# A change to a kernel

A Trainium2 kernel in Tile. Each change is traced through the code before it is run; then its result is given, and at the end why.

## The inputs

From the reference program:

~~~python
kernel_name = 'mk_conv_attn_hybrid_d2_conv_nchw256_76ff1d'
~~~

The reference program's inputs, by name, type and shape:

~~~text
x: float32 [2, 256, 56, 56]
L0_conv_w_qkv1: float32 [768, 256]
L0_conv_w_qkv2: float32 [768, 1, 3, 3]
L0_conv_rpb0: float32 [4, 13, 13]
L0_conv_rpb1: float32 [4, 13, 13]
L0_conv_w_proj: float32 [256, 256]
L1_attn_Wq: float32 [256, 256]
L1_attn_Wk: float32 [256, 256]
L1_attn_Wv: float32 [256, 256]
L1_attn_Wm: float32 [256, 256]
L1_attn_W1: float32 [512, 512]
L1_attn_W2: float32 [512, 256]
L1_attn_g1: float32 [256]
L1_attn_b1: float32 [256]
L1_attn_g2: float32 [256]
L1_attn_b2: float32 [256]
L1_ffn_Wr: float32 [256, 8]
L1_ffn_br: float32 [8]
L1_ffn_ln_g: float32 [8, 256]
L1_ffn_ln_b: float32 [8, 256]
L1_ffn_W1: float32 [8, 256, 1024]
L1_ffn_b1: float32 [8, 1024]
L1_ffn_W2: float32 [8, 1024, 256]
L1_ffn_b2: float32 [8, 256]
~~~

## The kernel

This version passes the check below. Parts that the changes do not touch are left out, as marked.

~~~python
from contextlib import ExitStack
import numpy as np
import concourse.bass as bass
import concourse.tile as tile
from concourse import mybir
from concourse.masks import make_identity
from concourse._compat import with_exitstack
F32 = mybir.dt.float32
AF = mybir.ActivationFunctionType
ALU = mybir.AluOpType
AX = mybir.AxisListType
PSUM = bass.MemoryType.PSUM
DRAM = bass.MemoryType.DRAM
P = 128
B, C, HH, WW = 2, 256, 56, 56
T = HH * WW
TT = 112
NT = T // TT
G = 448
NG = T // G
NH = 4
HD = 32
SCALE = HD**-0.5
NEG = -1e30
E = 8
FF = 1024
NJ = FF // P
def shape_constants():
    p = np.arange(P)
    g8 = ((p[:, None] // 8 == p[None] // 8) / 8.0).astype(np.float32)
    m32 = (p[:, None] // 32 == p[None] // 32).astype(np.float32)
    def col_mask(rows, n):
        c = np.tile(np.arange(n), rows)
        start = np.clip(c - 3, 0, n - 7)
        k = np.arange(n)[None]
        ok = (k >= start[:, None]) & (k < start[:, None] + 7)
        return np.where(ok, 0.0, NEG).astype(np.float32)
    def row_mask(rows, n):
        r = np.repeat(np.arange(rows), n)[:, None]
        j = np.arange(rows + 6)[None]
        return np.where((j >= r) & (j <= r + 6), 0.0, NEG).astype(np.float32)
    return {
        "c_g8": g8,
        "c_m32": m32,
        "c_cm0": col_mask(2, 56),
        "c_rm0": row_mask(2, 56),
        "c_cm1": col_mask(4, 28),
        "c_rm1": row_mask(4, 28),
        "c_iota": np.tile(np.arange(E, dtype=np.float32) - E, (TT, 1)),
    }
@with_exitstack
def hybrid_kernel(ctx: ExitStack, tc: tile.TileContext, a: dict, out: bass.AP):
    nc = tc.nc
    dram = ctx.enter_context(tc.tile_pool(name="dram", bufs=1, space=DRAM))
    const = ctx.enter_context(tc.tile_pool(name="const", bufs=1))
    tpool = ctx.enter_context(tc.tile_pool(name="tok", bufs=1))
    ident = const.tile([P, P], F32, name="ident")
    make_identity(nc, ident)
    mhalf = const.tile([P, 4], F32, name="mhalf")
    nc.vector.memset(mhalf, -0.5)
    t_sb = tpool.tile([TT, B * NT, C], F32, name="t_sb")
    def rstd_of(pool, var, eps, tag):
        n, m = var.shape
        r = pool.tile([n, m], F32, name=f"rs_{tag}", tag=f"rs_{tag}")
        nc.vector.tensor_scalar(r, var, eps, None, ALU.add)
        nc.gpsimd.tensor_tensor(r, r, mhalf[:n, :m], ALU.pow)
        return r
    def mean_var(pool, srcs, tag):
        n = len(srcs)
        st = pool.tile([TT, n, 6], F32, name=f"st_{tag}", tag=f"st_{tag}")
        mv = pool.tile([TT, n, 2], F32, name=f"mv_{tag}", tag=f"mv_{tag}")
        for i, s in enumerate(srcs):
            nc.vector.bn_stats(st[:, i, :], s)
            nc.vector.bn_aggr(mv[:, i, :], st[:, i, :])
        return mv
    def norm(out_, in_, mv, rstd, i):
        nc.vector.tensor_scalar(
            out_, in_, mv[:, i, 0:1], rstd[:, i : i + 1], ALU.subtract, ALU.mult
        )
    evac_n = [0]
    def evac(dst, src):
        evac_n[0] += 1
        if evac_n[0] % 2:
            nc.scalar.copy(dst, src)
        else:
            nc.vector.tensor_copy(dst, src)
    yd = [dram.tile([3 * C, T], F32, name=f"yd{b}") for b in range(B)]
    with ExitStack() as ph:
        wp = ph.enter_context(tc.tile_pool(name="p1w", bufs=1))
        xp = ph.enter_context(tc.tile_pool(name="p1x", bufs=2))
        yp = ph.enter_context(tc.tile_pool(name="p1y", bufs=2))
        cp = ph.enter_context(tc.tile_pool(name="p1c", bufs=3))
        sp = ph.enter_context(tc.tile_pool(name="p1s", bufs=2))
        ps_t = ph.enter_context(tc.tile_pool(name="p1pt", bufs=2, space=PSUM))
        ps_y = ph.enter_context(tc.tile_pool(name="p1py", bufs=3, space=PSUM))
        ps_c = ph.enter_context(tc.tile_pool(name="p1pc", bufs=2, space=PSUM))
        ps_g = ph.enter_context(tc.tile_pool(name="p1pg", bufs=1, space=PSUM))
        xv = a["x"].rearrange("b (ct p) h w -> b p ct (h w)", p=P)
        xs = []
        for b in range(B):
            x_sb = xp.tile([P, 2, T], F32, name="x_sb")
# ... lines 102 to 105 left out
        g8 = wp.tile([P, P], F32, name="g8")
        nc.sync.dma_start(g8, a["c_g8"])
        wq1 = wp.tile([P, 2, 3 * C], F32, name="wq1")
        nc.sync.dma_start(wq1, a["w_qkv1_t"].rearrange("(ct p) o -> p ct o", p=P))
        w2 = wp.tile([P, 6, 9], F32, name="w2")
# ... lines 111 to 115 left out
        for oc in on_pe:
            d = wp.tile([P, 9, P], F32, name=f"diag{oc}")
# ... lines 118 to 120 left out
        for b in range(B):
            x_sb = xs[b]
            st = sp.tile([P, 2, NG, 6], F32, name="st")
            mv = sp.tile([P, 2, 2], F32, name="mv")
# ... lines 125 to 128 left out
            gps = ps_g.tile([P, 4], F32, name="gps")
            gm = sp.tile([P, 2], F32, name="gm")
            nc.tensor.matmul(gps[:, 0:2], g8, mv[:, :, 0], start=True, stop=True)
            nc.vector.tensor_copy(gm, gps[:, 0:2])
            dv = sp.tile([P, 2], F32, name="dv")
# ... lines 134 to 138 left out
            for i in range(NT // 2):
                tp = ps_t.tile([TT, 2, C], F32, name="tp")
# ... lines 141 to 154 left out
            for oc in range(6):
                ypad = yp.tile([P, HH + 2, WW + 2], F32, name="ypad")
# ... lines 157 to 164 left out
                for g in range(NG):
                    py = ps_y.tile([P, G], F32, name="py")
# ... lines 167 to 178 left out
                for hf in range(2):
                    r0 = hf * HH // 2
                    yc = cp.tile([P, HH // 2, WW], F32, name="yc")
                    if oc in on_pe:
                        for g0, rows in ((0, 8), (8, 8), (16, 8), (24, 4)):
                            pc = ps_c.tile([P, 8, WW], F32, name="pc")
# ... lines 185 to 208 left out
    with ExitStack() as ph:
        bp = ph.enter_context(tc.tile_pool(name="p2b", bufs=1))
        kvp = ph.enter_context(tc.tile_pool(name="p2kv", bufs=2))
        op = ph.enter_context(tc.tile_pool(name="p2o", bufs=1))
        ldp = ph.enter_context(tc.tile_pool(name="p2l", bufs=2))
        qp = ph.enter_context(tc.tile_pool(name="p2q", bufs=2))
        ap_ = ph.enter_context(tc.tile_pool(name="p2a", bufs=4))
        sm = ph.enter_context(tc.tile_pool(name="p2s", bufs=4))
        ps_s = ph.enter_context(tc.tile_pool(name="p2ps", bufs=2, space=PSUM))
        ps_p = ph.enter_context(tc.tile_pool(name="p2pp", bufs=2, space=PSUM))
        ps_o = ph.enter_context(tc.tile_pool(name="p2po", bufs=1, space=PSUM))
        ps_m = ph.enter_context(tc.tile_pool(name="p2pm", bufs=1, space=PSUM))
        wpr = bp.tile([P, 2, C], F32, name="wpr")
        nc.sync.dma_start(wpr, a["w_proj_t"].rearrange("(s p) o -> p s o", p=P))
        bt, bi = [], []
        for s, (rows, n, nm, shift) in enumerate(((2, 56, 12, 1), (4, 28, 10, 3))):
            pitch = n + 12
            wide = n * (pitch + 1)
            row = ldp.tile([NH * 13, 13], F32, name=f"rrow{s}", bufs=1)
            nc.sync.dma_start(row, a[f"L0_conv_rpb{s}"].rearrange("h i j -> (h i) j"))
            pad = ldp.tile([NH * 13, n, pitch + 1], F32, name=f"rpad{s}", tag="rpad", bufs=1)
# ... lines 230 to 233 left out
            rp = dram.tile([NH * 13, wide], F32, name=f"rp{s}")
            nc.sync.dma_start(rp, pad.rearrange("p c x -> p (c x)"))
            cm = bp.tile([TT, n], F32, name=f"cm{s}")
            nc.sync.dma_start(cm, a[f"c_cm{s}"])
            rm = bp.tile([TT, rows + 6], F32, name=f"rm{s}")
            nc.sync.dma_start(rm, a[f"c_rm{s}"])
            tb = bp.tile([TT, NH, nm, n], F32, name=f"bt{s}")
# ... lines 241 to 252 left out
            ti = bp.tile([TT, NH, rows + 6, n], F32, name=f"bi{s}")
# ... lines 254 to 262 left out
        def attend(qT, kT, k0, nk, bias, chunks):
            po = ps_o.tile([P, TT], F32, name="po")
            for pr in range(2):
                s_ps = ps_s.tile([TT, 2, 512], F32, name="s_ps")
# ... lines 267 to 271 left out
                s_sb = ap_.tile([TT, 2, G], F32, name="s_sb")
                sv = s_sb[:, :, :nk]
                nc.vector.tensor_tensor(sv, s_ps[:, :, :nk], bias[:, 2 * pr : 2 * pr + 2, :], ALU.add)
                nmx = sm.tile([TT, 2], F32, name="nmx")
                nc.vector.tensor_reduce(nmx, sv, AX.X, ALU.max, negate=True)
                den = sm.tile([TT, 2], F32, name="den")
# ... lines 278 to 282 left out
                rden = sm.tile([TT, 2], F32, name="rden")
# ... lines 284 to 288 left out
                for j in range(2):
                    h = 2 * pr + j
                    hs = slice(HD * h, HD * (h + 1))
                    pt = ps_p.tile([TT, 4, TT], F32, name="pt")
                    pT = ap_.tile([TT, 4, TT], F32, name="pT")
# ... lines 294 to 308 left out
        for b in range(B):
            ytok = yd[b].rearrange("c t -> (c t)").rearrange("(n f) -> n f", f=3 * C)
            ysub = ytok.rearrange("(r pi c pj) f -> pi pj r c f", pi=2, pj=2, c=28)
            oT1 = op.tile([P, T], F32, name="oT1")
            oT1v = oT1.rearrange("p (r pi c pj) -> p pi pj r c", pi=2, pj=2, c=28)
            f = P
            v1 = kvp.tile([TT, 4, 8, P], F32, name="v1", tag="v")
            kT = kvp.tile([P, 4, 784], F32, name="kT1", tag="kT", bufs=1)
            for pi in range(2):
                for pj in range(2):
                    kk = 2 * pi + pj
                    y1 = ysub[pi, pj]
                    k_ld = ldp.tile([TT, 8, P], F32, name="k_ld")
                    q_ld = ldp.tile([TT, 7, P], F32, name="q_ld")
# ... lines 323 to 329 left out
                    pm = ps_m.tile([P, G], F32, name="pm")
# ... lines 331 to 333 left out
                    pm = ps_m.tile([P, G], F32, name="pm")
# ... lines 335 to 340 left out
                    qT = qp.tile([P, 7, TT], F32, name="qT1", tag="qT")
                    for j0, j1 in ((0, 4), (4, 7)):
                        pm = ps_m.tile([P, G], F32, name="pm")
# ... lines 344 to 373 left out
            v0 = kvp.tile([TT, 29, P], F32, name="v0", tag="v")
            kT = kvp.tile([P, T], F32, name="kT0", tag="kT", bufs=1)
# ... lines 376 to 379 left out
            for g in range(NG + 1):
                pm = ps_m.tile([P, G], F32, name="pm")
                k_ld = ldp.tile([TT, 8, P], F32, name="k_ld")
# ... lines 383 to 396 left out
            for i in range(NT):
                if i % 4 == 0:
                    q_ld = ldp.tile([TT, 7, P], F32, name="q_ld")
                    nc.sync.dma_start(q_ld[:, 0:4, :], qall[:, i : i + 4, 0:P])
                    pm = ps_m.tile([P, G], F32, name="pm")
                    for j in range(4):
                        nc.tensor.transpose(pm[:, j * TT : (j + 1) * TT], q_ld[:, j, :], ident[:TT, :TT])
                    qT = qp.tile([P, 7, TT], F32, name="qT0", tag="qT")
# ... lines 405 to 419 left out
                o0 = qp.tile([P, TT], F32, name="o0")
                nc.scalar.copy(o0, po)
                pj_ = ps_m.tile([TT, C], F32, name="pj", tag="pm")
                nc.tensor.matmul(pj_, oT1[:, i * TT : (i + 1) * TT], wpr[:, 1, :], start=True, stop=False)
                nc.tensor.matmul(pj_, o0, wpr[:, 0, :], start=False, stop=True)
                ti = t_sb[:, b * NT + i, :]
                nc.vector.tensor_tensor(ti, pj_, ti, ALU.add)
    w1p = ctx.enter_context(tc.tile_pool(name="moew1", bufs=2))
    xtp = ctx.enter_context(tc.tile_pool(name="xT", bufs=1))
    w_all_p = ctx.enter_context(tc.tile_pool(name="wall", bufs=1))
    xT = [xtp.tile([P, 2, T], F32, name=f"xT{b}") for b in range(B)]
    w_all = w_all_p.tile([TT, B * NT, E], F32, name="w_all")
    def load_w1(e):
        w1e = w1p.tile([P, 2, FF], F32, name="w1e")
        nc.sync.dma_start(w1e, a["L1_ffn_W1"][e].rearrange("(ct p) f -> p ct f", p=P))
        return w1e
    w1_next = load_w1(0)
    with ExitStack() as ph:
        wp = ph.enter_context(tc.tile_pool(name="p3w", bufs=1))
        wk = ph.enter_context(tc.tile_pool(name="p3k", bufs=2))
        big = ph.enter_context(tc.tile_pool(name="p3g", bufs=1))
        sm = ph.enter_context(tc.tile_pool(name="p3s", bufs=3))
        ps_b = ph.enter_context(tc.tile_pool(name="p3pb", bufs=4, space=PSUM))
        ps_2 = ph.enter_context(tc.tile_pool(name="p3p2", bufs=2, space=PSUM))
        ps_k = ph.enter_context(tc.tile_pool(name="p3pk", bufs=1, space=PSUM))
        def load(name, src, shape):
            w = wp.tile(shape, F32, name=name)
            nc.gpsimd.dma_start(w, src)
            return w
        def rows(name, n):
            return a[name].rearrange("(k p) o -> p k o", p=P)
        wkv = wp.tile([P, 2, 2 * C], F32, name="wkv")
        nc.gpsimd.dma_start(wkv[:, :, 0:C], rows("L1_attn_Wk", 2))
        nc.gpsimd.dma_start(wkv[:, :, C : 2 * C], rows("L1_attn_Wv", 2))
        wq = load("wq", rows("L1_attn_Wq", 2), [P, 2, C])
# ... lines 455 to 457 left out
        wr = load("wr", rows("L1_ffn_Wr", 2), [P, 2, E])
        m32 = load("m32", a["c_m32"], [P, P])
        iota = load("iota", a["c_iota"], [TT, E])
        b2e = load("b2e", a["L1_ffn_b2"], [E, C])
        g1b1 = wp.tile([P, 2, 2], F32, name="g1b1")
        with nc.allow_non_contiguous_dma(reason="512 values"):
# ... lines 464 to 469 left out
        brb = load("brb", a["L1_ffn_br"].partition_broadcast(TT), [TT, E])
        def elu1(dst, src, tag):
            m = wk.tile(list(src.shape), F32, name=f"elu_{tag}", tag=f"elu_{tag}")
            nc.vector.tensor_scalar(m, src, 0.0, None, ALU.min)
            nc.scalar.activation(m, m, AF.Exp)
            nc.vector.scalar_tensor_tensor(dst, src, 0.0, m, ALU.max, ALU.add)
        def transpose_tile(pts, k, src):
            for ct in range(2):
                nc.tensor.transpose(
                    pts[ct][:, k * TT : (k + 1) * TT], src[:, ct * P : (ct + 1) * P], ident[:TT, :TT]
                )
        def bc(x, n):
            return x.unsqueeze(2).to_broadcast([x.shape[0], x.shape[1], n])
        def top_two(lg, wout):
            mx = sm.tile([TT, 4], F32, name="mx")
            p = sm.tile([TT, 4, E], F32, name="prob")
            iob = iota.unsqueeze(1).to_broadcast([TT, 4, E])
            nc.vector.tensor_tensor(p, lg, brb.unsqueeze(1).to_broadcast([TT, 4, E]), ALU.add)
            nc.vector.tensor_reduce(mx, p, AX.X, ALU.max)
            nc.vector.tensor_tensor(p, p, bc(mx, E), ALU.subtract)
            nc.scalar.activation(p, p, AF.Exp)
            ms, ohs = [], []
            for k in range(2):
                m = sm.tile([TT, 4], F32, name=f"m{k}")
                oh = sm.tile([TT, 4, E], F32, name=f"oh{k}")
                ix = sm.tile([TT, 4], F32, name=f"ix{k}")
                nc.vector.tensor_reduce(m, p, AX.X, ALU.max)
                nc.vector.tensor_tensor(oh, p, bc(m, E), ALU.is_equal)
                nc.vector.tensor_tensor(oh, oh, iob, ALU.mult)
                nc.vector.tensor_reduce(ix, oh, AX.X, ALU.min)
                nc.vector.tensor_tensor(oh, iob, bc(ix, E), ALU.is_equal)
                if k == 0:
                    nc.vector.scalar_tensor_tensor(p, oh, -4.0, p, ALU.mult, ALU.add)
                ms.append(m)
                ohs.append(oh)
            r = sm.tile([TT, 4], F32, name="rsum")
            nc.vector.tensor_tensor(r, ms[0], ms[1], ALU.add)
            nc.vector.reciprocal(r, r)
            for k in range(2):
                nc.vector.tensor_tensor(ms[k], ms[k], r, ALU.mult)
                nc.vector.tensor_tensor(ohs[k], ohs[k], bc(ms[k], E), ALU.mult)
            nc.vector.tensor_tensor(wout, ohs[0], ohs[1], ALU.add)
        for b in range(B):
            kvps = [ps_k.tile([P, P + 1], F32, name=f"kvps{hg}") for hg in range(2)]
            for g in range(NG):
                n0 = b * NT + 4 * g
                tiles = [t_sb[:, n0 + k, :] for k in range(4)]
                mv = mean_var(sm, tiles, "t")
                rs = rstd_of(sm, mv[:, :, 1], 1e-5, "t")
                xt = wk.tile([TT, 4, C], F32, name="xt")
                pts = [ps_b.tile([P, G], F32, name="pts", tag="pb") for _ in range(2)]
# ... lines 521 to 526 left out
                for ct in range(2):
                    evac(xT[b][:, ct, g * G : (g + 1) * G], pts[ct])
                for k in range(4):
                    i = 4 * g + k
                    kv = ps_b.tile([TT, 2 * C], F32, name="kv", tag="pb")
                    for ct in range(2):
                        nc.tensor.matmul(
                            kv, xT[b][:, ct, i * TT : (i + 1) * TT], wkv[:, ct, :],
                            start=(ct == 0), stop=(ct == 1),
                        )
                    ks = wk.tile([TT, C], F32, name="ks")
                    elu1(ks, kv[:, 0:C], "k")
                    vs = wk.tile([TT, 2, P + 1], F32, name="vs")
# ... lines 540 to 547 left out
            for hg in range(2):
                kvm = wk.tile([P, P], F32, name=f"kvm{hg}")
                nc.vector.scalar_tensor_tensor(kvm, kvps[hg][:, 0:P], 1.0 / T, m32, ALU.mult, ALU.mult)
                kcol = sm.tile([P, 1], F32, name=f"kcol{hg}")
                nc.vector.tensor_copy(kcol, kvps[hg][:, P : P + 1])
                ksm = wk.tile([P, P], F32, name=f"ksm{hg}")
# ... lines 554 to 556 left out
            def attend_merge(g):
                cols = slice(g * G, (g + 1) * G)
                qT = big.tile([P, 2, G], F32, name="qTl")
                msgT = big.tile([P, 2, G], F32, name="msgT")
                for oc in range(2):
                    pq = ps_b.tile([P, G], F32, name="pq", tag="pb")
                    for ct in range(2):
                        nc.tensor.matmul(
                            pq, wq[:, ct, oc * P : (oc + 1) * P], xT[b][:, ct, cols],
# ... lines 566 to 568 left out
                for hg in range(2):
                    pn = ps_b.tile([P, G], F32, name="pn", tag="pb")
                    pd = ps_b.tile([P, G], F32, name="pd", tag="pb")
                    nc.tensor.matmul(pd, ksb[hg], qT[:, hg, :], start=True, stop=True)
                    nc.tensor.matmul(pn, kvb[hg], qT[:, hg, :], start=True, stop=True)
                    z = wk.tile([P, G], F32, name="z")
# ... lines 575 to 577 left out
                pts = [ps_b.tile([P, G], F32, name="pts", tag="pb") for _ in range(2)]
                for pr in range(2):
                    pm = ps_2.tile([TT, 2, C], F32, name="pm2")
# ... lines 581 to 589 left out
                    mn = wk.tile([TT, 2, C], F32, name="mn")
# ... lines 591 to 593 left out
                m2T = big.tile([P, 2, G], F32, name="m2T", bufs=2)
# ... lines 595 to 599 left out
            def feed_forward(g, m2T):
                cols = slice(g * G, (g + 1) * G)
                n0 = b * NT + 4 * g
                hT = big.tile([P, 4, G], F32, name="hTl")
                for oc in range(4):
                    p1 = ps_b.tile([P, G], F32, name="p1", tag="pb")
                    for k in range(4):
                        rhs = xT[b][:, k, cols] if k < 2 else m2T[:, k - 2, :]
                        nc.tensor.matmul(
                            p1, fw1[:, k, oc * P : (oc + 1) * P], rhs, start=(k == 0), stop=(k == 3)
                        )
                    nc.scalar.activation(hT[:, oc, :], p1, AF.Relu)
                for pr in range(2):
                    pm = ps_2.tile([TT, 2, C], F32, name="pm2")
# ... lines 614 to 622 left out
                    mn = wk.tile([TT, 2, C], F32, name="mn")
# ... lines 624 to 627 left out
                    nc.gpsimd.tensor_tensor(mn, mn, b2.unsqueeze(1).to_broadcast([TT, 2, C]), ALU.add)
                    nc.gpsimd.tensor_tensor(tt, tt, mn, ALU.add)
            def route(g):
                cols = slice(g * G, (g + 1) * G)
                n0 = b * NT + 4 * g
                tiles = [t_sb[:, n0 + k, :] for k in range(4)]
                mv = mean_var(sm, tiles, "t")
                rs = rstd_of(sm, mv[:, :, 1], 1e-5, "t")
                xt = wk.tile([TT, 4, C], F32, name="xt")
                pts = [ps_b.tile([P, G], F32, name="pts", tag="pb") for _ in range(2)]
                for k in range(4):
                    norm(xt[:, k, :], tiles[k], mv, rs, k)
                    transpose_tile(pts, k, xt[:, k, :])
                x2T = big.tile([P, 2, G], F32, name="x2T")
                for ct in range(2):
                    evac(x2T[:, ct, :], pts[ct])
                mv = mean_var(sm, [xt[:, k, :] for k in range(4)], "t")
                rs = rstd_of(sm, mv[:, :, 1], 1e-5, "t")
                pts = [ps_b.tile([P, G], F32, name="pts", tag="pb") for _ in range(2)]
                for k in range(4):
                    norm(xt[:, k, :], xt[:, k, :], mv, rs, k)
                    transpose_tile(pts, k, xt[:, k, :])
                for ct in range(2):
                    evac(xT[b][:, ct, cols], pts[ct])
                pl = ps_2.tile([TT, 4, E], F32, name="pl", tag="pm2")
                for k in range(4):
                    for ct in range(2):
                        nc.tensor.matmul(
                            pl[:, k, :], x2T[:, ct, k * TT : (k + 1) * TT], wr[:, ct, :],
                            start=(ct == 0), stop=(ct == 1),
                        )
                wg = w_all[:, n0 : n0 + 4, :]
                top_two(pl, wg)
                pw = ps_2.tile([E, 4, TT], F32, name="pw", tag="pm2")
                for k in range(4):
                    nc.tensor.transpose(pw[:, k, :], w_all[:, n0 + k, :], ident[:TT, :TT])
                wT = sm.tile([E, 4, TT], F32, name="wT", bufs=2)
                nc.scalar.copy(wT, pw)
                for pr in range(2):
                    pm = ps_2.tile([TT, 2, C], F32, name="pm2")
                    for k in range(2):
                        nc.tensor.matmul(pm[:, k, :], wT[:, 2 * pr + k, :], b2e, start=True, stop=True)
                    tt = t_sb[:, n0 + 2 * pr : n0 + 2 * pr + 2, :]
                    nc.vector.tensor_tensor(tt, pm, tt, ALU.add)
# ... lines 672 to 679 left out
    with ExitStack() as ph:
        wp = ph.enter_context(tc.tile_pool(name="p4w", bufs=1))
        w2p = ph.enter_context(tc.tile_pool(name="p4w2", bufs=2))
        xp = ph.enter_context(tc.tile_pool(name="p4x", bufs=2))
        hp = ph.enter_context(tc.tile_pool(name="p4h", bufs=2))
        ps_h = ph.enter_context(tc.tile_pool(name="p4ph", bufs=4, space=PSUM))
        ps_y = ph.enter_context(tc.tile_pool(name="p4py", bufs=2, space=PSUM))
        ps_t = ph.enter_context(tc.tile_pool(name="p4pt", bufs=2, space=PSUM))
        lg = wp.tile([P, 2, E], F32, name="lg")
        nc.sync.dma_start(lg, a["ln_g_t"].rearrange("(ct p) e -> p ct e", p=P))
        lb = wp.tile([P, 2, E], F32, name="lb")
        nc.sync.dma_start(lb, a["ln_b_t"].rearrange("(ct p) e -> p ct e", p=P))
        b1 = wp.tile([P, NJ, E], F32, name="b1")
        nc.sync.dma_start(b1, a["b1_t"].rearrange("(j p) e -> p j e", p=P))
        ov = out.rearrange("b (ct p) h w -> b ct p (h w)", p=P)
        for e in range(E):
            w1e = w1_next
            w2e = w2p.tile([P, NJ, C], F32, name="w2e")
            nc.sync.dma_start(w2e, a["L1_ffn_W2"][e].rearrange("(j p) d -> p j d", p=P))
            if e + 1 < E:
                w1_next = load_w1(e + 1)
            for b in range(B):
                for g in range(NG):
                    n0 = b * NT + 4 * g
                    xe = xp.tile([P, 2, G], F32, name="xe")
                    for ct in range(2):
                        nc.vector.tensor_scalar(
                            xe[:, ct, :], xT[b][:, ct, g * G : (g + 1) * G],
                            lg[:, ct, e : e + 1], lb[:, ct, e : e + 1], ALU.mult, ALU.add,
                        )
                    hT = hp.tile([P, NJ, G], F32, name="hT")
                    for j in range(NJ):
                        p1 = ps_h.tile([P, G], F32, name="ph")
                        for ct in range(2):
                            nc.tensor.matmul(
                                p1, w1e[:, ct, j * P : (j + 1) * P], xe[:, ct, :],
                                start=(ct == 0), stop=(ct == 1),
                            )
                        nc.scalar.activation(hT[:, j, :], p1, AF.Gelu, bias=b1[:, j, e : e + 1])
                    for pr in range(2):
                        py = ps_y.tile([TT, 2, C], F32, name="py2")
                        for k in range(2):
                            n = 2 * pr + k
                            for j in range(NJ):
                                nc.tensor.matmul(
                                    py[:, k, :], hT[:, j, n * TT : (n + 1) * TT], w2e[:, j, :],
                                    start=(j == 0), stop=(j == NJ - 1),
                                )
                            tt = t_sb[:, n0 + n, :]
                            nc.vector.scalar_tensor_tensor(
                                tt, py[:, k, :], w_all[:, n0 + n, e : e + 1], tt, ALU.mult, ALU.add
                            )
                    if e == E - 1:
                        for ct in range(2):
                            pt = ps_t.tile([P, G], F32, name="pto")
                            for k in range(4):
                                nc.tensor.transpose(
                                    pt[:, k * TT : (k + 1) * TT],
                                    t_sb[:, n0 + k, ct * P : (ct + 1) * P],
                                    ident[:TT, :TT],
                                )
                            o_sb = xp.tile([P, G], F32, name="o_sb")
                            nc.vector.tensor_copy(o_sb, pt)
                            nc.sync.dma_start(ov[b, ct, :, g * G : (g + 1) * G], o_sb)
_SAME = [
# ... lines 745 to 749 left out
_TURNED = {
# ... lines 751 to 756 left out
def kernel(**inputs):
# ... lines 758 to 764 left out
    aps = {
        n[3:]: nc.dram_tensor(n, v.shape, mybir.dt.from_np(v.dtype), kind="ExternalInput").ap()
        for n, v in arrays.items()
    }
    out = nc.dram_tensor("out_0", (B, C, HH, WW), F32, kind="ExternalOutput").ap()
# ... lines 770 to 774 left out
~~~

## The check

Each version is built for the chip and then run in the instruction-level simulator with its race detector on. The run must end, and the outputs must be finite and agree with the reference within bounds. A version can fail by a data race, a semaphore race, a deadlock, NaN or inf, wrong values, a read of memory that it has not written, or a refusal by the build. The simulator fills memory that was never written with NaN and refuses most reads of bytes that still belong to an earlier tile. Tile gives a tile its slot at its first write; tiles of one tag take their slots in the order in which the code first writes them, while other ready work may be reordered; a deadlock over slots is found when the kernel is built. The race detector takes semaphore waits and drains, with what follows from them, as order. Queue order serves between TensorE's matmuls and transposes, except in the row-tile case below; on another engine it does not order a compute instruction's write after an earlier compute instruction's read, whatever the distance. It also counts as data races, when nothing orders them, two engines on one PSUM bank and 32-partition quadrant, reads included; two matmuls from different row tiles of one tiling mode into one bank and quadrant; and two Pool instructions in which different Q7 cores both read or both write the same 16 partitions, the cores being counted from each operand's start partition. A wait on an engine's compute instruction covers its earlier compute instructions. Most reads of SBUF or PSUM bytes last written under another tensor's name are refused, padding included.

## Change 1, to the kernel above

~~~diff
--- before.py
+++ after.py
@@ -25,6 +25,13 @@
 E = 8
 FF = 1024
 NJ = FF // P
+N = B * T
+K = 2
+ST = 256
+RG = T * B + ST
+NTL = (N * K + E * (ST - 1)) // ST
+NDUM = NTL - N * K // ST
+XW = C + 2
 def shape_constants():
     p = np.arange(P)
     g8 = ((p[:, None] // 8 == p[None] // 8) / 8.0).astype(np.float32)
@@ -39,6 +46,8 @@
         r = np.repeat(np.arange(rows), n)[:, None]
         j = np.arange(rows + 6)[None]
         return np.where((j >= r) & (j <= r + 6), 0.0, NEG).astype(np.float32)
+    fill = np.zeros((ST, XW), np.float32)
+    fill[:, C] = N * K + np.arange(ST)
     return {
         "c_g8": g8,
         "c_m32": m32,
@@ -46,6 +55,17 @@
         "c_rm0": row_mask(2, 56),
         "c_cm1": col_mask(4, 28),
         "c_rm1": row_mask(4, 28),
+        "c_tri": (np.arange(TT)[:, None] < np.arange(TT)[None]).astype(np.float32),
+        "c_ebase": np.tile(np.arange(E, dtype=np.float32) * RG, (P, 1)),
+        "c_dest": (
+            K * (np.arange(B * NT)[None, :, None] * TT + np.arange(TT)[:, None, None])
+            + np.arange(K)[None, None]
+        ).astype(np.float32),
+        "c_fill": fill,
+        "c_steps": np.tile(ST * np.arange(N // ST + 1, dtype=np.float32), (P, 1)),
+        "c_cum": np.tile((np.arange(E)[:, None] >= np.arange(E)[None]).astype(np.float32), (P, 1, 1)),
+        "c_tile": np.tile(np.arange(NTL, dtype=np.float32), (P, 1)),
+        "c_e": np.tile(np.arange(E, dtype=np.float32), (P, 1)),
         "c_iota": np.tile(np.arange(E, dtype=np.float32) - E, (TT, 1)),
     }
 @with_exitstack
@@ -77,6 +97,13 @@
         nc.vector.tensor_scalar(
             out_, in_, mv[:, i, 0:1], rstd[:, i : i + 1], ALU.subtract, ALU.mult
         )
+    def scatter(dst, index, src, group):
+        ins = nc.gpsimd.indirect_dma_start(
+            out=dst[:, :], out_offset=bass.IndirectOffsetOnAxis(ap=index, axis=0),
+            in_=src, in_offset=None,
+        )
+        tc.declare_no_dep(ins.ins, group=group, reason="rows of their own")
+        tc.add_to_no_dep_group(group, ins.ins)
     evac_n = [0]
     def evac(dst, src):
         evac_n[0] += 1
@@ -424,20 +451,18 @@
                 nc.tensor.matmul(pj_, o0, wpr[:, 0, :], start=False, stop=True)
                 ti = t_sb[:, b * NT + i, :]
                 nc.vector.tensor_tensor(ti, pj_, ti, ALU.add)
-    w1p = ctx.enter_context(tc.tile_pool(name="moew1", bufs=2))
-    xtp = ctx.enter_context(tc.tile_pool(name="xT", bufs=1))
-    w_all_p = ctx.enter_context(tc.tile_pool(name="wall", bufs=1))
-    xT = [xtp.tile([P, 2, T], F32, name=f"xT{b}") for b in range(B)]
-    w_all = w_all_p.tile([TT, B * NT, E], F32, name="w_all")
-    def load_w1(e):
-        w1e = w1p.tile([P, 2, FF], F32, name="w1e")
-        nc.sync.dma_start(w1e, a["L1_ffn_W1"][e].rearrange("(ct p) f -> p ct f", p=P))
-        return w1e
-    w1_next = load_w1(0)
+    xs = dram.tile([E * RG + NDUM * ST, XW], F32, name="xs")
+    y2 = dram.tile([K * N + ST, C], F32, name="y2")
+    for i in range(NDUM):
+        nc.sync.dma_start(xs[E * RG + i * ST : E * RG + (i + 1) * ST, :], a["c_fill"])
+    rtp = ctx.enter_context(tc.tile_pool(name="rt", bufs=1))
+    cnt = rtp.tile([TT, E], F32, name="cnt")
+    nc.gpsimd.memset(cnt, 0.0)
     with ExitStack() as ph:
         wp = ph.enter_context(tc.tile_pool(name="p3w", bufs=1))
         wk = ph.enter_context(tc.tile_pool(name="p3k", bufs=2))
         big = ph.enter_context(tc.tile_pool(name="p3g", bufs=1))
+        xtp = ph.enter_context(tc.tile_pool(name="xT", bufs=2))
         sm = ph.enter_context(tc.tile_pool(name="p3s", bufs=3))
         ps_b = ph.enter_context(tc.tile_pool(name="p3pb", bufs=4, space=PSUM))
         ps_2 = ph.enter_context(tc.tile_pool(name="p3p2", bufs=2, space=PSUM))
@@ -458,7 +483,11 @@
         wr = load("wr", rows("L1_ffn_Wr", 2), [P, 2, E])
         m32 = load("m32", a["c_m32"], [P, P])
         iota = load("iota", a["c_iota"], [TT, E])
-        b2e = load("b2e", a["L1_ffn_b2"], [E, C])
+        tri = load("tri", a["c_tri"], [TT, TT])
+        ebase = load("ebase", a["c_ebase"][:TT, :], [TT, E])
+        dest = load("dest", a["c_dest"], [TT, B * NT, K])
+        ones = wp.tile([TT, TT], F32, name="ones")
+        nc.gpsimd.memset(ones, 1.0)
         g1b1 = wp.tile([P, 2, 2], F32, name="g1b1")
         with nc.allow_non_contiguous_dma(reason="512 values"):
             for k, name in enumerate(("L1_attn_g1", "L1_attn_b1")):
@@ -480,11 +509,12 @@
                 )
         def bc(x, n):
             return x.unsqueeze(2).to_broadcast([x.shape[0], x.shape[1], n])
-        def top_two(lg, wout):
+        def top_two(lg, scale, row):
             mx = sm.tile([TT, 4], F32, name="mx")
             p = sm.tile([TT, 4, E], F32, name="prob")
             iob = iota.unsqueeze(1).to_broadcast([TT, 4, E])
-            nc.vector.tensor_tensor(p, lg, brb.unsqueeze(1).to_broadcast([TT, 4, E]), ALU.add)
+            nc.vector.tensor_tensor(p, lg, bc(scale, E), ALU.mult)
+            nc.vector.tensor_tensor(p, p, brb.unsqueeze(1).to_broadcast([TT, 4, E]), ALU.add)
             nc.vector.tensor_reduce(mx, p, AX.X, ALU.max)
             nc.vector.tensor_tensor(p, p, bc(mx, E), ALU.subtract)
             nc.scalar.activation(p, p, AF.Exp)
@@ -506,10 +536,10 @@
             nc.vector.tensor_tensor(r, ms[0], ms[1], ALU.add)
             nc.vector.reciprocal(r, r)
             for k in range(2):
-                nc.vector.tensor_tensor(ms[k], ms[k], r, ALU.mult)
-                nc.vector.tensor_tensor(ohs[k], ohs[k], bc(ms[k], E), ALU.mult)
-            nc.vector.tensor_tensor(wout, ohs[0], ohs[1], ALU.add)
+                nc.vector.tensor_tensor(row[:, :, k, C + 1], ms[k], r, ALU.mult)
+            return ohs
         for b in range(B):
+            xT = xtp.tile([P, 2, T], F32, name="xT")
             kvps = [ps_k.tile([P, P + 1], F32, name=f"kvps{hg}") for hg in range(2)]
             for g in range(NG):
                 n0 = b * NT + 4 * g
@@ -525,13 +555,13 @@
                     t_sb[:, n0 : n0 + 4, :], t_sb[:, n0 : n0 + 4, :], xt, ALU.add
                 )
                 for ct in range(2):
-                    evac(xT[b][:, ct, g * G : (g + 1) * G], pts[ct])
+                    evac(xT[:, ct, g * G : (g + 1) * G], pts[ct])
                 for k in range(4):
                     i = 4 * g + k
                     kv = ps_b.tile([TT, 2 * C], F32, name="kv", tag="pb")
                     for ct in range(2):
                         nc.tensor.matmul(
-                            kv, xT[b][:, ct, i * TT : (i + 1) * TT], wkv[:, ct, :],
+                            kv, xT[:, ct, i * TT : (i + 1) * TT], wkv[:, ct, :],
                             start=(ct == 0), stop=(ct == 1),
                         )
                     ks = wk.tile([TT, C], F32, name="ks")
@@ -562,7 +592,7 @@
                     pq = ps_b.tile([P, G], F32, name="pq", tag="pb")
                     for ct in range(2):
                         nc.tensor.matmul(
-                            pq, wq[:, ct, oc * P : (oc + 1) * P], xT[b][:, ct, cols],
+                            pq, wq[:, ct, oc * P : (oc + 1) * P], xT[:, ct, cols],
                             start=(ct == 0), stop=(ct == 1),
                         )
                     elu1(qT[:, oc, :], pq, "q")
@@ -604,7 +634,7 @@
                 for oc in range(4):
                     p1 = ps_b.tile([P, G], F32, name="p1", tag="pb")
                     for k in range(4):
-                        rhs = xT[b][:, k, cols] if k < 2 else m2T[:, k - 2, :]
+                        rhs = xT[:, k, cols] if k < 2 else m2T[:, k - 2, :]
                         nc.tensor.matmul(
                             p1, fw1[:, k, oc * P : (oc + 1) * P], rhs, start=(k == 0), stop=(k == 3)
                         )
@@ -628,27 +658,29 @@
                     nc.gpsimd.tensor_tensor(mn, mn, b2.unsqueeze(1).to_broadcast([TT, 2, C]), ALU.add)
                     nc.gpsimd.tensor_tensor(tt, tt, mn, ALU.add)
             def route(g):
-                cols = slice(g * G, (g + 1) * G)
                 n0 = b * NT + 4 * g
                 tiles = [t_sb[:, n0 + k, :] for k in range(4)]
                 mv = mean_var(sm, tiles, "t")
                 rs = rstd_of(sm, mv[:, :, 1], 1e-5, "t")
-                xt = wk.tile([TT, 4, C], F32, name="xt")
+                u = sm.tile([TT, 4], F32, name="u")
+                nc.vector.tensor_tensor(u, mv[:, :, 1], rs, ALU.mult)
+                nc.vector.tensor_tensor(u, u, rs, ALU.mult)
+                nc.vector.tensor_scalar(u, u, 1e-5, None, ALU.add)
+                rs2 = sm.tile([TT, 4], F32, name="rs2")
+                nc.gpsimd.tensor_tensor(rs2, u, mhalf[:TT, :], ALU.pow)
+                sd2 = sm.tile([TT, 4], F32, name="sd2")
+                nc.vector.tensor_tensor(sd2, u, rs2, ALU.mult)
+                nc.vector.tensor_tensor(rs, rs, rs2, ALU.mult)
+                row = wk.tile([TT, 4, K, XW], F32, name="row")
                 pts = [ps_b.tile([P, G], F32, name="pts", tag="pb") for _ in range(2)]
                 for k in range(4):
-                    norm(xt[:, k, :], tiles[k], mv, rs, k)
-                    transpose_tile(pts, k, xt[:, k, :])
+                    norm(row[:, k, 0, 0:C], tiles[k], mv, rs, k)
+                    transpose_tile(pts, k, row[:, k, 0, 0:C])
+                nc.gpsimd.tensor_copy(row[:, :, 1, 0:C], row[:, :, 0, 0:C])
+                nc.gpsimd.tensor_copy(row[:, :, :, C], dest[:, n0 : n0 + 4, :])
                 x2T = big.tile([P, 2, G], F32, name="x2T")
                 for ct in range(2):
                     evac(x2T[:, ct, :], pts[ct])
-                mv = mean_var(sm, [xt[:, k, :] for k in range(4)], "t")
-                rs = rstd_of(sm, mv[:, :, 1], 1e-5, "t")
-                pts = [ps_b.tile([P, G], F32, name="pts", tag="pb") for _ in range(2)]
-                for k in range(4):
-                    norm(xt[:, k, :], xt[:, k, :], mv, rs, k)
-                    transpose_tile(pts, k, xt[:, k, :])
-                for ct in range(2):
-                    evac(xT[b][:, ct, cols], pts[ct])
                 pl = ps_2.tile([TT, 4, E], F32, name="pl", tag="pm2")
                 for k in range(4):
                     for ct in range(2):
@@ -656,19 +688,28 @@
                             pl[:, k, :], x2T[:, ct, k * TT : (k + 1) * TT], wr[:, ct, :],
                             start=(ct == 0), stop=(ct == 1),
                         )
-                wg = w_all[:, n0 : n0 + 4, :]
-                top_two(pl, wg)
-                pw = ps_2.tile([E, 4, TT], F32, name="pw", tag="pm2")
+                ohs = top_two(pl, sd2, row)
+                m = sm.tile([TT, 4, E], F32, name="chosen")
+                nc.vector.tensor_tensor(m, ohs[0], ohs[1], ALU.add)
+                before = sm.tile([TT, 4, E], F32, name="before")
+                nc.vector.tensor_copy(before[:, 0, :], cnt)
                 for k in range(4):
-                    nc.tensor.transpose(pw[:, k, :], w_all[:, n0 + k, :], ident[:TT, :TT])
-                wT = sm.tile([E, 4, TT], F32, name="wT", bufs=2)
-                nc.scalar.copy(wT, pw)
-                for pr in range(2):
-                    pm = ps_2.tile([TT, 2, C], F32, name="pm2")
-                    for k in range(2):
-                        nc.tensor.matmul(pm[:, k, :], wT[:, 2 * pr + k, :], b2e, start=True, stop=True)
-                    tt = t_sb[:, n0 + 2 * pr : n0 + 2 * pr + 2, :]
-                    nc.vector.tensor_tensor(tt, pm, tt, ALU.add)
+                    nxt = before[:, k + 1, :] if k < 3 else cnt
+                    nc.vector.tensor_tensor(nxt, before[:, k, :], m[:, k, :], ALU.add)
+                pp = ps_2.tile([TT, 4, E], F32, name="pp", tag="pm2")
+                nc.tensor.matmul(pp, tri, m, start=True, stop=False)
+                nc.tensor.matmul(pp, ones, before, start=False, stop=True)
+                slot = sm.tile([TT, 4, E], F32, name="slot")
+                nc.vector.tensor_tensor(slot, pp, ebase.unsqueeze(1).to_broadcast([TT, 4, E]), ALU.add)
+                si = sm.tile([TT, K, 4], mybir.dt.int32, name="si")
+                for k in range(K):
+                    sf = sm.tile([TT, 4], F32, name=f"sf{k}")
+                    nc.vector.tensor_tensor(ohs[k], ohs[k], slot, ALU.mult)
+                    nc.vector.tensor_reduce(sf, ohs[k], AX.X, ALU.add)
+                    nc.vector.tensor_copy(si[:, k, :], sf)
+                for k in range(4):
+                    for kk in range(K):
+                        scatter(xs, si[:, kk, k : k + 1], row[:, k, kk, :], "xs")
             m2Ts = {}
             for step in range(NG + 2):
                 if step < NG:
@@ -679,68 +720,159 @@
                     route(step - 2)
     with ExitStack() as ph:
         wp = ph.enter_context(tc.tile_pool(name="p4w", bufs=1))
-        w2p = ph.enter_context(tc.tile_pool(name="p4w2", bufs=2))
-        xp = ph.enter_context(tc.tile_pool(name="p4x", bufs=2))
+        w1p = ph.enter_context(tc.tile_pool(name="p4w1", bufs=3))
+        w2p = ph.enter_context(tc.tile_pool(name="p4w2", bufs=3))
+        xp = ph.enter_context(tc.tile_pool(name="p4x", bufs=3))
         hp = ph.enter_context(tc.tile_pool(name="p4h", bufs=2))
         ps_h = ph.enter_context(tc.tile_pool(name="p4ph", bufs=4, space=PSUM))
         ps_y = ph.enter_context(tc.tile_pool(name="p4py", bufs=2, space=PSUM))
         ps_t = ph.enter_context(tc.tile_pool(name="p4pt", bufs=2, space=PSUM))
-        lg = wp.tile([P, 2, E], F32, name="lg")
-        nc.sync.dma_start(lg, a["ln_g_t"].rearrange("(ct p) e -> p ct e", p=P))
-        lb = wp.tile([P, 2, E], F32, name="lb")
-        nc.sync.dma_start(lb, a["ln_b_t"].rearrange("(ct p) e -> p ct e", p=P))
-        b1 = wp.tile([P, NJ, E], F32, name="b1")
-        nc.sync.dma_start(b1, a["b1_t"].rearrange("(j p) e -> p j e", p=P))
+        def load(name, src, shape):
+            w = wp.tile(shape, F32, name=name)
+            nc.scalar.dma_start(w, src)
+            return w
+        sel = wp.tile([P, 4 + NJ, E], F32, name="sel")
+        nc.scalar.dma_start(sel[:, 0:2, :], a["ln_g_t"].rearrange("(ct p) e -> p ct e", p=P))
+        nc.scalar.dma_start(sel[:, 2:4, :], a["ln_b_t"].rearrange("(ct p) e -> p ct e", p=P))
+        nc.scalar.dma_start(sel[:, 4:, :], a["b1_t"].rearrange("(j p) e -> p j e", p=P))
+        ebase = load("ebase4", a["c_ebase"], [P, E])
+        steps = load("steps", a["c_steps"], [P, N // ST + 1])
+        cum = load("cum", a["c_cum"], [P, E, E])
+        tnum = load("tnum", a["c_tile"], [P, NTL])
+        enum = load("enum", a["c_e"], [P, E])
+        ones = wp.tile([TT, P], F32, name="ones4")
+        nc.vector.memset(ones, 1.0)
+        pc = ps_t.tile([P, E], F32, name="pc", tag="pt")
+        nc.tensor.matmul(pc, ones, cnt, start=True, stop=True)
+        ce = wp.tile([P, E], F32, name="ce")
+        nc.vector.tensor_copy(ce, pc)
+        endf = wp.tile([P, E], F32, name="endf")
+        nc.vector.tensor_tensor(endf, ce, ebase, ALU.add)
+        endi = wp.tile([P, E], mybir.dt.int32, name="endi")
+        nc.vector.tensor_copy(endi, endf)
+        ns = N // ST + 1
+        gt = wp.tile([P, E, ns], F32, name="gt")
+        nc.vector.tensor_tensor(
+            gt, ce.unsqueeze(2).to_broadcast([P, E, ns]),
+            steps.unsqueeze(1).to_broadcast([P, E, ns]), ALU.is_gt,
+        )
+        nt = wp.tile([P, E], F32, name="nt")
+        nc.vector.tensor_reduce(nt, gt, AX.X, ALU.add)
+        nc.vector.tensor_tensor(cum, cum, nt.unsqueeze(1).to_broadcast([P, E, E]), ALU.mult)
+        incl = wp.tile([P, E], F32, name="incl")
+        nc.vector.tensor_reduce(incl, cum, AX.X, ALU.add)
+        ge = wp.tile([P, NTL, E], F32, name="ge")
+        nc.vector.tensor_tensor(
+            ge, tnum.unsqueeze(2).to_broadcast([P, NTL, E]),
+            incl.unsqueeze(1).to_broadcast([P, NTL, E]), ALU.is_ge,
+        )
+        et = wp.tile([P, NTL], F32, name="et")
+        nc.vector.tensor_reduce(et, ge, AX.X, ALU.add)
+        nc.vector.tensor_scalar(et, et, float(E - 1), None, ALU.min)
+        tab = wp.tile([P, 2, NTL], mybir.dt.int32, name="tab")
+        nc.vector.tensor_copy(tab[:, 0, :], et)
+        skip = wp.tile([P, E], F32, name="skip")
+        nc.vector.tensor_scalar(skip, nt, -float(ST), float(RG), ALU.mult, ALU.add)
+        nc.vector.tensor_tensor(ge, ge, skip.unsqueeze(1).to_broadcast([P, NTL, E]), ALU.mult)
+        rt = wp.tile([P, NTL], F32, name="rt")
+        nc.vector.tensor_reduce(rt, ge, AX.X, ALU.add)
+        nc.vector.scalar_tensor_tensor(rt, tnum, float(ST), rt, ALU.mult, ALU.add)
+        nc.vector.tensor_copy(tab[:, 1, :], rt)
+        oh = wp.tile([P, NTL, E], F32, name="oh")
+        nc.vector.tensor_tensor(
+            oh, et.unsqueeze(2).to_broadcast([P, NTL, E]),
+            enum.unsqueeze(1).to_broadcast([P, NTL, E]), ALU.is_equal,
+        )
+        def value(ap, top):
+            return nc.values_load(
+                ap, engines=[mybir.EngineType.SP], min_val=0, max_val=top,
+                skip_runtime_bounds_check_because="ranks and tile numbers are bounded by the counts",
+            )
+        for e in range(E):
+            r = value(endi[0:1, e : e + 1], E * RG - ST)
+            nc.sync.dma_start(xs[bass.ds(r, ST), :], a["c_fill"])
+        def fetch(t):
+            e = value(tab[0:1, 0, t : t + 1], E - 1)
+            r = value(tab[0:1, 1, t : t + 1], E * RG + (NDUM - 1) * ST)
+            xr = xp.tile([P, 2, XW], F32, name="xr")
+            nc.sync.dma_start(xr, xs[bass.ds(r, ST), :].rearrange("(p j) c -> p j c", j=2))
+            w1e = w1p.tile([P, 2, FF], F32, name="w1e")
+            nc.sync.dma_start(
+                w1e, a["L1_ffn_W1"][bass.ds(e, 1)].rearrange("one (ct p) f -> p (one ct) f", p=P)
+            )
+            w2e = w2p.tile([P, NJ, C], F32, name="w2e")
+            nc.sync.dma_start(
+                w2e, a["L1_ffn_W2"][bass.ds(e, 1)].rearrange("one (j p) d -> p (one j) d", p=P)
+            )
+            b2e = xp.tile([P, C], F32, name="b2e")
+            nc.sync.dma_start(
+                b2e, a["L1_ffn_b2"][bass.ds(e, 1)].rearrange("one d -> (one d)").partition_broadcast(P)
+            )
+            return xr, w1e, w2e, b2e
+        for t in range(NTL):
+            xr, w1e, w2e, b2e = fetch(t)
+            idi = xp.tile([P, 2], mybir.dt.int32, name="idi")
+            nc.vector.tensor_copy(idi, xr[:, :, C])
+            so = xp.tile([P, 4 + NJ, E], F32, name="so")
+            nc.gpsimd.tensor_tensor(
+                so, sel, oh[:, t, :].unsqueeze(1).to_broadcast([P, 4 + NJ, E]), ALU.mult
+            )
+            sv = xp.tile([P, 4 + NJ], F32, name="sv")
+            nc.vector.tensor_reduce(sv, so, AX.X, ALU.add)
+            px = ps_t.tile([P, 2, 2, P], F32, name="px", tag="pt")
+            for ct in range(2):
+                for j in range(2):
+                    nc.tensor.transpose(px[:, ct, j, :], xr[:, j, ct * P : (ct + 1) * P], ident)
+            xe = xp.tile([P, 2, ST], F32, name="xe")
+            for ct in range(2):
+                nc.vector.tensor_scalar(
+                    xe[:, ct, :], px[:, ct, :, :].rearrange("p j t -> p (j t)"),
+                    sv[:, ct : ct + 1], sv[:, 2 + ct : 3 + ct], ALU.mult, ALU.add,
+                )
+            hT = hp.tile([P, NJ, ST], F32, name="hT")
+            for j in range(NJ):
+                p1 = ps_h.tile([P, ST], F32, name="ph")
+                for ct in range(2):
+                    nc.tensor.matmul(
+                        p1, w1e[:, ct, j * P : (j + 1) * P], xe[:, ct, :],
+                        start=(ct == 0), stop=(ct == 1),
+                    )
+                nc.scalar.activation(hT[:, j, :], p1, AF.Gelu, bias=sv[:, 4 + j : 5 + j])
+            py = ps_y.tile([P, 2, C], F32, name="py2")
+            for h in range(2):
+                for j in range(NJ):
+                    nc.tensor.matmul(
+                        py[:, h, :], hT[:, j, h * P : (h + 1) * P], w2e[:, j, :],
+                        start=(j == 0), stop=(j == NJ - 1),
+                    )
+            yt = xp.tile([P, 2, C], F32, name="yt")
+            nc.vector.tensor_tensor(yt, py, b2e.unsqueeze(1).to_broadcast([P, 2, C]), ALU.add)
+            for h in range(2):
+                nc.gpsimd.tensor_scalar(
+                    yt[:, h, :], yt[:, h, :], xr[:, h, C + 1 : C + 2], 1.0, ALU.mult, ALU.mult
+                )
+                scatter(y2, idi[:, h : h + 1], yt[:, h, :], "y2")
         ov = out.rearrange("b (ct p) h w -> b ct p (h w)", p=P)
-        for e in range(E):
-            w1e = w1_next
-            w2e = w2p.tile([P, NJ, C], F32, name="w2e")
-            nc.sync.dma_start(w2e, a["L1_ffn_W2"][e].rearrange("(j p) d -> p j d", p=P))
-            if e + 1 < E:
-                w1_next = load_w1(e + 1)
-            for b in range(B):
-                for g in range(NG):
-                    n0 = b * NT + 4 * g
-                    xe = xp.tile([P, 2, G], F32, name="xe")
-                    for ct in range(2):
-                        nc.vector.tensor_scalar(
-                            xe[:, ct, :], xT[b][:, ct, g * G : (g + 1) * G],
-                            lg[:, ct, e : e + 1], lb[:, ct, e : e + 1], ALU.mult, ALU.add,
-                        )
-                    hT = hp.tile([P, NJ, G], F32, name="hT")
-                    for j in range(NJ):
-                        p1 = ps_h.tile([P, G], F32, name="ph")
-                        for ct in range(2):
-                            nc.tensor.matmul(
-                                p1, w1e[:, ct, j * P : (j + 1) * P], xe[:, ct, :],
-                                start=(ct == 0), stop=(ct == 1),
-                            )
-                        nc.scalar.activation(hT[:, j, :], p1, AF.Gelu, bias=b1[:, j, e : e + 1])
-                    for pr in range(2):
-                        py = ps_y.tile([TT, 2, C], F32, name="py2")
-                        for k in range(2):
-                            n = 2 * pr + k
-                            for j in range(NJ):
-                                nc.tensor.matmul(
-                                    py[:, k, :], hT[:, j, n * TT : (n + 1) * TT], w2e[:, j, :],
-                                    start=(j == 0), stop=(j == NJ - 1),
-                                )
-                            tt = t_sb[:, n0 + n, :]
-                            nc.vector.scalar_tensor_tensor(
-                                tt, py[:, k, :], w_all[:, n0 + n, e : e + 1], tt, ALU.mult, ALU.add
-                            )
-                    if e == E - 1:
-                        for ct in range(2):
-                            pt = ps_t.tile([P, G], F32, name="pto")
-                            for k in range(4):
-                                nc.tensor.transpose(
-                                    pt[:, k * TT : (k + 1) * TT],
-                                    t_sb[:, n0 + k, ct * P : (ct + 1) * P],
-                                    ident[:TT, :TT],
-                                )
-                            o_sb = xp.tile([P, G], F32, name="o_sb")
-                            nc.vector.tensor_copy(o_sb, pt)
-                            nc.sync.dma_start(ov[b, ct, :, g * G : (g + 1) * G], o_sb)
+        yv = y2[0 : K * N, :].rearrange("(n p two) c -> p n two c", p=TT, two=K)
+        for b in range(B):
+            for g in range(NG):
+                n0 = b * NT + 4 * g
+                yr = hp.tile([TT, 4, K, C], F32, name="yr")
+                nc.sync.dma_start(yr, yv[:, n0 : n0 + 4])
+                tt = t_sb[:, n0 : n0 + 4, :]
+                nc.gpsimd.tensor_tensor(yr[:, :, 0, :], yr[:, :, 0, :], yr[:, :, 1, :], ALU.add)
+                nc.vector.tensor_tensor(tt, tt, yr[:, :, 0, :], ALU.add)
+                for ct in range(2):
+                    pt = ps_t.tile([P, G], F32, name="pto", tag="pt")
+                    for k in range(4):
+                        nc.tensor.transpose(
+                            pt[:, k * TT : (k + 1) * TT],
+                            t_sb[:, n0 + k, ct * P : (ct + 1) * P],
+                            ident[:TT, :TT],
+                        )
+                    o_sb = xp.tile([P, G], F32, name="o_sb")
+                    evac(o_sb, pt)
+                    nc.scalar.dma_start(ov[b, ct, :, g * G : (g + 1) * G], o_sb)
 _SAME = [
     "x", "L0_conv_w_qkv2", "L0_conv_rpb0", "L0_conv_rpb1",
     "L1_attn_Wq", "L1_attn_Wk", "L1_attn_Wv", "L1_attn_Wm", "L1_attn_W1", "L1_attn_W2",
~~~

### Trace

1. Hunks in order.
- Constants: N=6272, K=2, ST=256, RG=6528, NTL=(12544+2040)//256=56, NDUM=56−49=7, XW=258.
- `fill`, plus tables `c_tri`, `c_ebase`, `c_dest`, `c_steps` (25 columns), `c_cum`, `c_tile`, `c_e`.
- `scatter`: GpSimd indirect DMA in a no-dependency group.
- Pools `moew1`, `wall` go; DRAM `xs` [54016,258], `y2` [12800,256], `cnt` added.
- `xT` becomes per-batch, bufs=2, inside phase 3.
- Loads `tri`, `ebase`, `dest`; `ones`.
- `top_two` scales logits, writes `row[:, :, k, C+1]`.
- `xT[b]` renamed in four places.
- `route`: fused norms, `row`, ranks in `pp` (tag `pm2`), scatters to `xs`.
- Phase 4: tile tables, register-offset DMAs, 56 expert tiles, scatters to `y2`, final gather; tag `pt` shared by `pc`, `px`, `pto`.

2. Omitted code. Parts of attend, attend_merge, feed_forward and kernel are left out; the verdict rests on the printed lines.

3. Fused norm. After the first norm the mean is 0 and the variance var·rs². So `u` = var·rs²+1e-5, `rs2` = u^-0.5, and `rs*rs2` gives the twice-normed value. `sd2 = u*rs2` = sqrt(u), so `lg*sd2` restores the once-normed logits. `top_two` reads one PSUM input, `lg`. The algebra agrees with the old router input.

4. Who writes `row`? Columns 0:C of slot 0 come from `norm`, slot 1 from the GpSimd copy, column C from `dest`, column C+1 from `top_two` for k=0,1. All 258 columns are written before the scatter. The two Pool copies start at partition 0 on every operand, so each core keeps its own 16 partitions.

5. Ranks. `before[:,0]=cnt`, `before[:,k+1]=before[:,k]+m[:,k]`, and k=3 writes `cnt`. `matmul(pp, tri, m)` gives out[i] = Σ_{p<i} m[p], since `tri[p,i]=p<i`. `matmul(pp, ones, before)` adds all earlier tiles' totals. One accumulation group, 32 columns. First trip: token p=0 gets slot e·6528+0. The last rank is at most 6271 < 6528. The two choices are distinct, because `p` of the first is lowered by 4. Indices are unique across all scatters, which justifies group "xs". Values stay below 2^24.

6. Fill and tile table. `endi` = count+e·RG, at most 7·6528+6272=51968 = E·RG−ST, matching the bound. Example: nt=(7,6,6,6,6,6,6,7), incl=(7,13,…,50).
- t=0: et=0, rt=0.
- t=7: et=1, rt=1792+(6528−1792)=6528.
- t=50, a dummy: rt=12800+52224−12800=52224=E·RG; et is clamped to 7.
- t=55: 52224+5·256.
Σnt ≥ 49, so at most 7 dummy tiles, top 52224+6·256, and `xs` holds 52224+1792 rows. An expert with nt=0 has incl equal to its predecessor's and is skipped with `skip`=RG. An expert's last tile reads below count+256, which the fill covers. No unwritten row of `xs` is fetched.

7. Duplicates within one `y2` scatter? `xr` partition p, j holds row r+2p+j. Real rows carry unique destinations below 12544. Fill rows in a tile are fill indices 0..m, giving 12544+index, each once. Within one DMA the indices are unique.

8. Duplicates across `y2` scatters? Expert 0's last tile (t=6 in the example) holds fill rows 0..m and writes `y2` rows 12544..12544+m. Expert 1's last tile (t=12) writes from 12544 again. Each dummy tile writes all rows 12544..12799: t=54, h=0 writes the even ones, and t=55, h=0 writes the same even ones. Σnt ≤ 56, and 56 tiles hold 14336 rows against 12544 real ones, so 1792 fill rows land on 256 destination rows. Overlap is therefore certain for any input. The reason "rows of their own" is false for group "y2".

9. Does anything else order those writes? `tc.declare_no_dep(ins.ins, group=group, ...)` removes the write-after-write edge. The Trainium skill, in "DMA: Bandwidth & Descriptors", states that DMAs on one queue are not ordered and that only a wait on the completion semaphore orders them. The remaining order comes from slot reuse: `yt` and `idi` live in `xp` with bufs=3. The first write of `yt` at trip t waits for the release of trip t−3's `yt`, which follows that trip's scatters. Scatter t is thus ordered after scatters t−3 and earlier, but slot reuse gives nothing for t−1 or t−2.
- Last tiles of different experts lie about six trips apart: ordered.
- Expert 7's last tile and the first dummy tile are adjacent, as are consecutive dummies.
Dummies number 56−Σnt. Σnt = 49 + padding/256; with eight experts the padding averages about 1024 rows, so Σnt is near 53 and about three dummies follow. Σnt=56 needs 1792 padding rows out of at most 2040, which is rare. With one dummy alone, t=54's fill rows still collide with t=55 unless expert 7's count is a multiple of 256. The scatters of t=54 and t=55 write the same `y2` bytes with no printed wait between them: a write-write race in DRAM. The data written is zero times a finite value, so the values themselves are harmless.

10. `xs` fills against other accesses. These DMAs are outside the no-dependency group, and the scatters name `dst[:, :]`. `endi` derives from `cnt`, not from scatter completion, so order rests on Tile's tracking of `xs`. The rows are disjoint in any case: scatters write below count, fills at count and above. The fetch reads after both through the tracked read-after-write on `xs`.

11. Final gather. `dest` = 2·(n·112+p)+k matches `"(n p two) c"`. Every row below 12544 is written once. `yt` = (py+b2e)·weight reproduces the removed `b2e` term. Tokens of `px[:,ct,j,:]` map to `xe` columns j·128+p and back to `py[:,h,:]` with h=j, consistent with `xr[:,h,C+1]` and `idi[:,h]`.

12. PSUM. `px` is 512 floats, one bank. Phase 4 uses 4+2+2=8 banks. In `py`, group h=0 ends before h=1 starts. GpSimd touches only SBUF tiles `so`, `yt`, `yr`.

13. SBUF, per partition. `t_sb` takes 56 KiB. Phase 4: `w1e` and `w2e` 24 KiB each, `hT` 16, `yr` 16, `xp` about 28, tables about 6: about 170 KiB, below 208. Phase 3 drops `moew1` (16 KiB), `w_all` and `wT`, and gains `row` (2×8256 B) and small tiles; `xT` stays 49 KiB. The net change is near zero.

14. Registers. `value` is called 8+112 times on SP in unrolled code. How many stay live depends on scheduling; the Trainium skill does not say. A refusal here is possible but not shown by the printed lines.

15. Weighing. Indices, coverage and arithmetic close in steps 3–7 and 11. A build refusal (step 14) would come first but is unproven. The unordered overlapping scatters into the dump rows of `y2` (steps 8–9) follow from printed lines for almost any routing. The forecast is a data race on `y2` rows 12544 and above near trips 53–55; a pass is expected only if waits generated for other purposes happen to order those scatters.

Verdict before the run: it fails with a data race (chance of passing: 30 in 100).

### Result

The version failed with a data race.

~~~text
RaceCondition: Single-core race (core 0)
WRITE(y2_10424) without proper synchronization with prior op WRITE(y2_10424) that updates DMASW3_49 to 480, but this WRITE only waited on DMASW3_49 >= 464. Both are SDMA packets (numbered per (queue, engine) ring, over the whole run, in the order their producers registered them): prior is packet #235 on SWDGE queue 0 (qPoolDynamic) engine 0; current is packet #237 on SWDGE queue 0 (qPoolDynamic) engine 0: same ring (engine 0), but no packet from #235 up to (not including) #237 carries DMB or WB, and a bit on the later packet itself orders nothing before it. Remedy: DMB or WB on the earlier pac [cut]
Prior Instruction I-20437 :  PL DMACopy wait:S[Pool_49]>=935 out=[dt.float32@y2_10424_set:[[256, 12800], [1, 256]]] in=[dt.float32@yt_20432_set:[[512, 128], [1, 256]], dt.int32@idi_20368_set:[[2, 128], [1, 1]], R[Pool_last_index_20435]] queue=qPoolDynamic mode=Copy oob_is_err=True cce_op=AluOpType.bypass single_packet=False ant_dge_precooked=False  update:S[DMASW3_49]+=16
Current Instruction I-20525 :  PL DMACopy wait:S[Pool_49]>=937 out=[dt.float32@y2_10424_set:[[256, 12800], [1, 256]]] in=[dt.float32@yt_20520_set:[[512, 128], [1, 256]], dt.int32@idi_20456_set:[[2, 128], [1, 1]], R[Pool_last_index_20523]] queue=qPoolDynamic mode=Copy oob_is_err=True cce_op=AluOpType.bypass single_packet=False ant_dge_precooked=False  update:S[DMASW5_49]+=16
~~~

## Trying a fix

Steps 8 and 9 found this fault: I-20437 and I-20525 are scatters to `y2_10424`, whose `yt` and `idi` numbers differ by 88 alike, likely one trip apart. `c_fill` must give every padding block its own destinations, so that the declared independence becomes true.

~~~diff
--- before.py
+++ after.py
@@ -47,6 +47,6 @@
         j = np.arange(rows + 6)[None]
         return np.where((j >= r) & (j <= r + 6), 0.0, NEG).astype(np.float32)
-    fill = np.zeros((ST, XW), np.float32)
-    fill[:, C] = N * K + np.arange(ST)
+    fill = np.zeros(((E + NDUM) * ST, XW), np.float32)
+    fill[:, C] = N * K + np.arange((E + NDUM) * ST)
     return {
         "c_g8": g8,
@@ -453,7 +453,7 @@
                 nc.vector.tensor_tensor(ti, pj_, ti, ALU.add)
     xs = dram.tile([E * RG + NDUM * ST, XW], F32, name="xs")
-    y2 = dram.tile([K * N + ST, C], F32, name="y2")
+    y2 = dram.tile([K * N + (E + NDUM) * ST, C], F32, name="y2")
     for i in range(NDUM):
-        nc.sync.dma_start(xs[E * RG + i * ST : E * RG + (i + 1) * ST, :], a["c_fill"])
+        nc.sync.dma_start(xs[E * RG + i * ST : E * RG + (i + 1) * ST, :], a["c_fill"][(E + i) * ST : (E + i + 1) * ST, :])
     rtp = ctx.enter_context(tc.tile_pool(name="rt", bufs=1))
     cnt = rtp.tile([TT, E], F32, name="cnt")
@@ -791,5 +791,5 @@
         for e in range(E):
             r = value(endi[0:1, e : e + 1], E * RG - ST)
-            nc.sync.dma_start(xs[bass.ds(r, ST), :], a["c_fill"])
+            nc.sync.dma_start(xs[bass.ds(r, ST), :], a["c_fill"][e * ST : (e + 1) * ST, :])
         def fetch(t):
             e = value(tab[0:1, 0, t : t + 1], E - 1)
~~~

Eight expert blocks and seven dummy blocks get 15·256 separate rows, so `y2` grows to 16384 rows and the largest index is 16383, exact in float32. Each fill row is fetched at most once, so no two scatters share a destination. The final gather still reads only the first 12544 rows. SBUF and PSUM are unchanged. The left-out host code must take the larger `c_fill` by its shape, and a later fault in the final gather could still show. Chance of passing: 85 in 100.

The patched version passed the check.

The run confirms the cause and that the left-out host code, at which the forecast guessed, takes the larger `c_fill`. For the check the patch cures the fault without added order, at the price of 3584 more rows in `y2` and in `c_fill`. The trip distance stays likely. Both fill hunks ran together, so neither is proven alone; the patched version was not run on a chip.

## Why change 1 failed

Two writes to the same bytes, even within one ring, are ordered by a wait on the first DMA's full completion semaphore, not by the queue: the Trainium skill, "DMA: Bandwidth & Descriptors". Before the change the experts summed into `t_sb` with VectorE instructions that Tile ordered. On a chip no harm to the result follows by the code: `yv` reads `y2[0 : K * N, :]`, which leaves out the racing rows (not run).

On a chip. Only the checker objects to this; by the code and the pages no harm to the result on a chip follows (not run).

The trace in hindsight. The forecast of a data race was right, and steps 8 and 9 decided it. The counts recompute: NTL 56, 14336−12544 = 1792 padding rows onto 256, bound 51968. Step 14 left a build refusal open; the kernel built and ran, so registers and space were not refused. The average of three dummy tiles in step 9 and trips 53–55 in step 15 were estimates; the message names no trip, so they stay likely. Step 12's list of the tiles that GpSimd touches is too short: the instruction that writes `so` also reads `sel` and `oh`, and the `tensor_scalar` on `yt` also reads `xr`; these too lie in SBUF, so its point about PSUM holds. The trace named no second fault, and the patched version passes with the ranks, the tile tables and the ordering of `xs` unchanged.

To carry over. When indirect scatters are declared independent of each other, check that destination rows are distinct across all DMAs of the group, padding and dummy rows included, not just within one DMA, or that other waits order the writes that overlap. A shared dump area leaves a race wherever no wait or drain, such as a wait that slot reuse brings, orders the writes.
